# A change to a kernel

A Trainium2 kernel in raw Bass for eight cores. Each change is traced through the code before it is run; then its result is given, and at the end why.

## The inputs

From the reference program:

~~~python
kernel_name = 'mk_seq_preln_d1_jaxref_r8_61cbba'
_drawn_inputs = setup_inputs
def setup_inputs(seed: int=0):
    np.random.seed(seed)
    _w = jnp.asarray
    def _L0_attn_setup():
        import jax, jax.numpy as jnp
        import numpy as np
        B, S, D = (4, 256, 128)
        H, K = (16, 64)
        EPS = 0.001
        key = jax.random.key(seed)
        ks = jax.random.split(key, 11)
        s = 0.02
        return {'x': jax.random.normal(ks[0], (B, S, D), jnp.float32), 'Wq': jax.random.normal(ks[1], (D, H, K), jnp.float32) * s, 'bq': jnp.zeros((H, K), jnp.float32), 'Wk': jax.random.normal(ks[2], (D, H, K), jnp.float32) * s, 'bk': jnp.zeros((H, K), jnp.float32), 'Wv': jax.random.normal(ks[3], (D, H, K), jnp.float32) * s, 'bv': jnp.zeros((H, K), jnp.float32), 'Wo': jax.random.normal(ks[4], (H, K, D), jnp.float32) * s, 'bo': jnp.zeros((D,), jnp.float32), 'gamma': jnp.ones((D,), jnp.float32), 'beta': jnp.zeros((D,), jnp.float32)}
    _L0_attn_in = _L0_attn_setup()
    def _L0_ffn_setup():
        import jax, jax.numpy as jnp
        import numpy as np
        B, S, D = (4, 256, 128)
        EXP = 4
        H = EXP * D
        E = 8
        TOP_K = 2
        key = jax.random.key(seed)
        ks = jax.random.split(key, 8)
        scale1 = 1.0 / np.sqrt(D)
        scale2 = 1.0 / np.sqrt(H)
        x = jax.random.normal(ks[0], (B, S, D), dtype=jnp.float32)
        W1 = jax.random.uniform(ks[1], (E, D, H), jnp.float32, -scale1, scale1)
        b1 = jax.random.uniform(ks[2], (E, H), jnp.float32, -scale1, scale1)
        W2 = jax.random.uniform(ks[3], (E, H, D), jnp.float32, -scale2, scale2)
        b2 = jax.random.uniform(ks[4], (E, D), jnp.float32, -scale2, scale2)
        Wr = jax.random.uniform(ks[5], (D, E), jnp.float32, -scale1, scale1)
        br = jax.random.uniform(ks[6], (E,), jnp.float32, -scale1, scale1)
        return {'input_emb': x, 'W1': W1, 'b1': b1, 'W2': W2, 'b2': b2, 'Wr': Wr, 'br': br}
    _L0_ffn_in = _L0_ffn_setup()
    _d = {'L0_attn_x': _L0_attn_in['x'], 'L0_attn_Wq': _L0_attn_in['Wq'], 'L0_attn_bq': _L0_attn_in['bq'], 'L0_attn_Wk': _L0_attn_in['Wk'], 'L0_attn_bk': _L0_attn_in['bk'], 'L0_attn_Wv': _L0_attn_in['Wv'], 'L0_attn_bv': _L0_attn_in['bv'], 'L0_attn_Wo': _L0_attn_in['Wo'], 'L0_attn_bo': _L0_attn_in['bo'], 'L0_attn_gamma': _L0_attn_in['gamma'], 'L0_attn_beta': _L0_attn_in['beta'], 'L0_ffn_W1': _L0_ffn_in['W1'], 'L0_ffn_b1': _L0_ffn_in['b1'], 'L0_ffn_W2': _L0_ffn_in['W2'], 'L0_ffn_b2': _L0_ffn_in['b2'], 'L0_ffn_Wr': _L0_ffn_in['Wr'], 'L0_ffn_br': _L0_ffn_in['br']}
    _x0 = _d['L0_attn_x']
    _d['L0_attn_x'] = jax.random.normal(jax.random.fold_in(jax.random.key(seed), 1), (4, 1024, 128), dtype=_x0.dtype)
    del _x0
    return _d
def setup_inputs(seed=0):
    import zlib
    import numpy as np
    out = dict(_drawn_inputs(seed))
    spreads = {'L0_attn_bq': (0.0, 0.8),
     'L0_attn_bk': (0.0, 0.8),
     'L0_attn_bv': (0.0, 0.1),
     'L0_attn_bo': (0.0, 0.1),
     'L0_attn_gamma': (1.0, 0.2),
     'L0_attn_beta': (0.0, 0.1)}
    factors = {'L0_attn_Wq': 8.0,
     'L0_attn_Wk': 8.0,
     'L0_attn_Wv': 8.0,
     'L0_ffn_b1': 7.641,
     'L0_ffn_b2': 6.454}
    for name, (base, spread) in spreads.items():
        noise = np.random.default_rng([zlib.crc32(name.encode()), seed]).standard_normal(out[name].shape)
        drawn = base * np.exp(spread * noise) if base else spread * noise
        out[name] = jnp.asarray(drawn.astype(out[name].dtype))
    for name, factor in factors.items():
        out[name] = (out[name] * factor).astype(out[name].dtype)
    return out
~~~

## The kernel

This version passes the check below. Parts that the changes do not touch are left out, as marked.

~~~python
from contextlib import ExitStack
import numpy as np
import concourse.bass as bass
from concourse import mybir
ALU = mybir.AluOpType
ACT = mybir.ActivationFunctionType
AX = mybir.AxisListType
F32 = mybir.dt.float32
F16 = mybir.dt.float16
BF16 = mybir.dt.bfloat16
P = 128
CORES = 8
HEADS, HEAD = 16, 64
HK = HEADS * HEAD
EXPERTS, HIDDEN = 8, 512
PAIRS = HEADS // 2
KEYS, QUERIES = 1024, 512
KT, QT = KEYS // P, QUERIES // P
HALF = QUERIES // 2
HT = HALF // P
FC = HIDDEN // P
UNITS = EXPERTS * FC
ATTN_EPS, LN_EPS = 1e-3, 1e-5
SCALE = HEAD ** -0.5
HEADROOM = 8.0
# ... lines 26 to 28 left out
COLS = DUP0 + 4
G0, BETA0, BO0, BR0 = 0, P, 2 * P, 3 * P
ROWS = BR0 + EXPERTS
WF = 2 * P
SLOTS_STAGE = 4
LATE = 9
STEPS = 8
TOTAL = PAIRS * STEPS
LAG = 3
RING = 4
STACKS = 3
SPLIT = PAIRS - 2
def step_parts(g):
    p, s = divmod(g, STEPS)
    if p < SPLIT:
        return p, s // 4, range(2 * (s % 4), 2 * (s % 4) + 2), 0, QUERIES
    half, r = divmod(g - SPLIT * STEPS, STEPS)
    return SPLIT + r // 4, r // 2 % 2, range(4 * (r % 2), 4 * (r % 2) + 4), half * HALF, HALF
def closes(g):
    return step_parts(g)[2][-1] == KT - 1
CLOSING = [g for g in range(TOTAL) if closes(g)]
CLOSED = {(step_parts(g)[0], step_parts(g)[3] // HALF): n + 1 for n, g in enumerate(CLOSING)}
CLOSE_BANK = [6] * (2 * SPLIT) + [6, 5] * 3 + [6, 4]
FIRST_USE = {}
# ... lines 53 to 56 left out
FIRST = [(0, "k0"), (0, "q"), (0, "k1"), (1, "k0"), (1, "k1"), (1, "q"), (0, "v0")]
FIRST_BANK = [2, 3, 6, 7, 2, 3, 6]
BY_BANK6 = (0, "v1")
BY_POOL = FIRST[2:]
# ... lines 61 to 71 left out
CTX_BEHIND, LAST_USE = ("ctx", PAIRS - 1, 0), ("ctx", PAIRS - 1, 1)
PROJ = list(FIRST)
USES = [("proj",) + FIRST[3], ("rows", 0, 0)]
# ... lines 75 to 82 left out
PROJ_AT = {what: i for i, what in enumerate(PROJ)}
LOW_AT = {what: i for i, what in enumerate(what for what in PROJ if what not in BY_POOL)}
ROWS_AT = {what[1:]: i for i, what in enumerate(u for u in USES if u[0] == "rows")}
CTX_AT = {what[1:]: i for i, what in enumerate(u for u in USES if u[0] == "ctx")}
FIRST_MAX, NATURAL_MAX = 8, 6
NATURAL = set(range(NATURAL_MAX)) | set(range(8, 12))
MAX_DONE = [8, 8, 9, 10, 12, 14, 15, 16]
MAX_FASTER = 44
def max_tiles(g):
    def done(i):
        if i < 0:
            return FIRST_MAX
        return MAX_DONE[i] if i < STEPS else min(i + 9 + max(0, min(i - MAX_FASTER, 4)), 8 * PAIRS)
    return range(done(g - 1), done(g))
UNIT, UNIT_BEFORE = {}, {}
_last = {}
def _take(use, unit):
    UNIT[use], UNIT_BEFORE[use] = unit, _last.get(unit)
    _last[unit] = use
# ... lines 102 to 107 left out
def scores_first(g):
    return g == 1
def close_first(g):
    return g >= TOTAL - 4
def low_by_vector(g):
    return (STEPS <= g < MAX_FASTER and g % 4 == 3) or g in (53, 55, 56, 58, 60, 61, 63)
def lows_done(g, by_vector):
    return sum(1 for i in range(g + 1) if low_by_vector(i) == by_vector)
LOADS_BEHIND_ROWS = {STEPS - 2: (1, 2), 2 * STEPS - 3: (3, 4), 3 * STEPS - 3: (5, 6), 4 * STEPS - 3: (7, 8)}
LATE_STEP = {min(4 + 6 * i, 50): i for i in range(LATE)}
WARM = 20
WARM_BETWEEN = 3, 2
HLAG = 6
HBUF = 8
SLOTS = 2 * UNITS
LOGITS, LOGITS_SHIFTED, LOGITS_EXP, ROUTING = (2, 29), (3, 30), (4, 32), (6, 34)
ROUTING_REST, ROUTING_T, B2_TERM = (8, 35), (14, UNITS + 14), (16, UNITS + 16)
CONTEXT_LEFT, PAIR_BEFORE_LAST = {2: TOTAL - 2, 3: TOTAL - 1}, 4
LAST_CTX, LAST_OUT, NORM_B, RESIDUAL_B, NORMALISE_B, X2_B = 5, 8, 11, 17, 22, 25
X2_BANK = (3, 7)
HIGH_A, LOW_B, HIGH_C = 0, 32, 64
STACK_ROWS = HIGH_C + EXPERTS
ROUTING_STACK = HLAG + FC, 36
def hidden_low_by_vector(u):
    return u % 4 == 3
def hidden_lows(u, by_vector):
    return sum(1 for i in range(u + 1) if hidden_low_by_vector(i) == by_vector)
def build_program():
    nc = bass.Bass("TRN2", target_bir_lowering=False)
    dram = {}
    for name, shape in (("x", [P, KT, P]), ("w_first", [P, 3, WF]), ("w_rest", [P, 3, HK - WF]),
                        ("cols", [P, COLS]), ("rows", [1, ROWS]), ("wr", [P, EXPERTS]),
                        ("b2", [EXPERTS, P]), ("late", [LATE, P, HK])):
        dram[name] = nc.dram_tensor(name, shape, F32, kind="ExternalInput").ap()
    out = nc.dram_tensor("out", [P, QT, P], F32, kind="ExternalOutput").ap()
    stack = ExitStack()
    with stack:
        def sb(name, shape, dt):
            return stack.enter_context(nc.sbuf_tensor(name, shape, dt))
        def sem(name):
            return stack.enter_context(nc.semaphore(name))
        psum = stack.enter_context(nc.psum_tensor("psum", [P, 8, 512], F32))
        ident, ident16 = sb("ident", [P, P], F32), sb("ident16", [P, P], F16)
        xb = sb("xb", [P, KT, P], F32)
        xn = sb("xn", [P, KT, P], F32)
        xT_hi, xT_lo = sb("xT_hi", [P, KEYS], F16), sb("xT_lo", [P, KEYS], F16)
        cols = sb("cols_sb", [P, COLS], F32)
        rows = sb("rows_sb", [P, ROWS], F32)
        wr_sb, b2_sb = sb("wr_sb", [P, EXPERTS], F32), sb("b2_sb", [STACK_ROWS, P], F32)
        b2_stack = sb("b2_stack", [STACK_ROWS, P], F16)
        neg_half = sb("neg_half", [P, KT], F32)
        stage = sb("stage", [P, SLOTS_STAGE, HK], F32)
        w_hi, w_lo = sb("w_hi", [P, 3, HK], F16), sb("w_lo", [P, 3, HK], F16)
        late_hi, late_lo = sb("late_hi", [P, LATE, HK], F16), sb("late_lo", [P, LATE, HK], F16)
        st, mv = sb("st", [P, KT, 6], F32), sb("mv", [P, KT, 2], F32)
        var_eps, rstd = sb("var_eps", [P, KT], F32), sb("rstd", [P, KT], F32)
        q_nat, k_nat = sb("q_nat", [P, 2, 2, QUERIES], F16), sb("k_nat", [P, 2, 2, KEYS], F16)
        q_both = sb("q_both", [P, STACKS, 2, 2, QUERIES], F16)
        q_stack, q_max = q_both[:, :, :, 0, :], q_both[:, :, :, 1, :]
        k_stack = sb("k_stack", [P, STACKS, 2, KEYS], F16)
        k_one = sb("k_one", [P, STACKS, 2, KEYS], F16)
        v_ext = sb("v_ext", [P, 2, KT, 2, V1 + 1], F16)
        mcol, mrow = sb("mcol", [P, 2, 2, QT], F32), sb("mrow", [QT, 2, 2, P], F16)
        probs, probs_lo = sb("probs", [P, RING, 2 * 512], F32), sb("probs_lo", [P, RING, 2 * 512], F16)
        rden = sb("rden", [P, 2, QT], F32)
        ctx = sb("ctx", [P, 2, QT, P], F32)
        cT_hi, cT_lo = sb("cT_hi", [P, PAIRS, QUERIES], F16), sb("cT_lo", [P, PAIRS, QUERIES], F16)
        y = sb("y", [P, QT, P], F32)
        st2, mv2 = sb("st2", [P, QT, 6], F32), sb("mv2", [P, 2, QT, 2], F32)
        var_eps2, rstd2 = sb("var_eps2", [P, 2, QT], F32), sb("rstd2", [P, 2, QT], F32)
        x2 = sb("x2", [P, QT, P], F32)
        x2T = sb("x2T", [P, QUERIES], F32)
        x2_hi, x2_lo = sb("x2_hi", [P, QUERIES], F16), sb("x2_lo", [P, QUERIES], F16)
        lg, lg2, ex, rest, wsel, rt = (sb(n, [P, QT, EXPERTS], F32)
                                       for n in ("lg", "lg2", "ex", "rest", "wsel", "rt"))
        top, rs = sb("top", [P, QT, 8], F32), sb("rs", [P, 2, QT], F32)
        rt_stack, rT = sb("rt_stack", [P, QT, STACK_ROWS], F16), sb("rT", [STACK_ROWS, QUERIES], F16)
        h32, h_lo = sb("h32", [P, HBUF, HALF], F32), sb("h_lo", [P, HBUF, HALF], F16)
        def high_half(ap):
            return ap.bitcast(BF16).rearrange("p (n two) -> p n two", two=2)[:, :, 1]
        s_x = [sem(f"x_loaded{i}") for i in range(2)]
        s_w0, s_w0r = sem("pair0_kq_weights_loaded"), sem("other_first_weights_loaded")
        s_table = sem("act_table_used")
        s_w1 = [sem(f"rest_of_{n}_weights_loaded") for n in "kqv"]
        s_cols, s_small = sem("bias_cols_loaded"), sem("small_loaded")
        s_late = [sem(f"late_loaded{i}") for i in range(SLOTS_STAGE)]
        s_ident16, s_b2_clear, s_b2_high, s_b2_low = (sem(n) for n in ("ident16_ready", "b2_cleared", "b2_hi_ready",
                                                                       "b2_lo_ready"))
        s_stack_clear, s_rt_high, s_rt_stack = (sem(n) for n in ("routing_stack_cleared", "routing_hi_ready",
                                                                 "routing_stack_ready"))
        s_ident0, s_ident, s_half = sem("ident_cleared"), sem("ident_ready"), sem("neg_half_ready")
        s_ones, s_one = sem("ones_rows_ready"), sem("ones_columns_ready")
        s_var, s_rstd = sem("ln1_variance"), sem("ln1_rstd")
        s_xn = sem("ln1_tile_done")
        s_xT, s_xTh, s_xTl = sem("xT_in_psum"), sem("xT_hi_ready"), sem("xT_lo_ready")
        s_w0h, s_w0l = sem("w0_hi_ready"), sem("w0_lo_ready")
        s_wh, s_whp, s_wl = sem("w_hi_ready"), sem("w_hi_by_gpsimd"), sem("w_lo_ready")
        s_lwh, s_lwl = sem("late_hi_ready"), sem("late_lo_ready")
        s_bo, s_beta = sem("bo_added"), sem("beta_added")
        s_pj, s_phi, s_plo = sem("projected"), sem("projection_hi"), sem("projection_lo")
        s_c32, s_plp = sem("projection_float32"), sem("projection_lo_by_gpsimd")
        s_kq = [sem(f"stacks_placed{b}") for b in range(STACKS)]
        s_lo1 = [sem(f"second_stacks_placed{b}") for b in range(STACKS)]
# ... lines 211 to 229 left out
        def low_done(what):
            if what in BY_POOL:
                return s_plp, BY_POOL.index(what) + 1
            return s_plo, LOW_AT[what] + 1
        def projection_read(what):
            if what == (0, "k1"):
                return s_c32, 1
            return (s_phi, PROJ_AT[what] + 1) if what in BY_POOL else low_done(what)
        def unit_free(use):
            before = UNIT_BEFORE[use]
            return (s_exp, before[1] + 1) if before[0] == "scores" else (s_red, before[1] + 1)
        def unit_banks(use):
            return psum[:, 2 * UNIT[use]:2 * UNIT[use] + 2, :]
        def chunk32(k):
            return probs[:, 1 + k % 6 // 2, k % 2 * 512:(k % 2 + 1) * 512]
        def bank7_free(use):
            before = USES[USES.index(use) - 1]
            if before[0] == "proj":
                return projection_read(before[1:])
            if before[0] == "rows":
                return s_mr, ROWS_AT[before[1:]] + 1
            return s_ctl, CTX_AT[before[1:]] + 1
        def placed_before(pair):
            return pair // STACKS + 1
        def stacks_placed(pair):
            return s_kq[pair % STACKS], 16 * 8 * placed_before(pair)
        def second_stacks_placed(pair):
            return s_lo1[pair % STACKS], 16 * 2 * placed_before(pair)
        def proj_bank(i):
            if PROJ[i] == BY_BANK6:
                return 6
            return FIRST_BANK[i] if i < len(FIRST) else 7
        WHICH = {"k": 0, "q": 1, "v": 2}
        def ctx_queries(pair, half):
            return slice(0, QUERIES) if pair < SPLIT else slice(HALF * half, HALF * (half + 1))
        FIRST_PART = [(slice(0, 2), slice(P, WF)), (2, slice(0, WF))]
        def pair_bias(pair, piece):
            c = (BQ0 if piece[0] == "q" else BK0) + pair
            return cols[:, c:c + 1]
        def sync_program(sp):
            for i in range(2):
                sp.dma_start(xb[:, QT * i:QT * (i + 1), :], dram["x"][:, QT * i:QT * (i + 1), :]).then_inc(s_x[i], 16)
            sp.dma_start(stage[:, 0:2, 0:P], dram["w_first"][:, 0:2, 0:P]).then_inc(s_w0, 16)
            sp.dma_start(cols[:], dram["cols"]).then_inc(s_cols, 16)
            sp.dma_start(stage[:, 0:2, P:WF], dram["w_first"][:, 0:2, P:WF]).then_inc(s_w0r, 16)
            sp.dma_start(stage[:, 2, 0:WF], dram["w_first"][:, 2, :]).then_inc(s_w0r, 16)
            for n in range(3):
                sp.dma_start(stage[:, n, WF:HK], dram["w_rest"][:, n, :]).then_inc(s_w1[n], 16)
            def load_late(i):
                sp.dma_start(stage[:, (3 + i) % SLOTS_STAGE, :], dram["late"][i]).then_inc(s_late[(3 + i) % SLOTS_STAGE], 16)
# ... lines 280 to 285 left out
            def place_k_high(pair):
                b = pair % STACKS
                sp.wait_ge(s_phi, PROJ_AT[pair, "k1"] + 1)
                for h in range(2):
                    r = slice(h * HEAD, (h + 1) * HEAD)
                    sp.dma_start(k_stack[0:HEAD, b, h, :], k_nat[r, pair % 2, 0, :]).then_inc(s_kq[b], 16)
                    sp.dma_start(k_stack[HEAD:P, b, h, :], k_nat[r, pair % 2, 0, :]).then_inc(s_kq[b], 16)
            def place_k_low(pair):
                b = pair % STACKS
                if pair == 0:
                    sp.wait_ge(*low_done((0, "k0")))
                sp.wait_ge(*low_done((pair, "k1")))
                for h in range(2):
                    sp.dma_start(k_one[0:HEAD, b, h, :],
                                 k_nat[h * HEAD:(h + 1) * HEAD, pair % 2, 1, :]).then_inc(s_lo1[b], 16)
            def place_q_high(pair):
                b = pair % STACKS
                sp.wait_ge(s_phi, PROJ_AT[pair, "q"] + 1)
                for h in range(2):
                    high = q_nat[h * HEAD:(h + 1) * HEAD, pair % 2, 0, :].unsqueeze(1).to_broadcast([HEAD, 2, QUERIES])
                    sp.dma_start(q_both[0:HEAD, b, h, :, :], high).then_inc(s_kq[b], 16)
            def place_q_low(pair):
                b = pair % STACKS
                sp.wait_ge(*low_done((pair, "q")))
                for h in range(2):
                    sp.dma_start(q_stack[HEAD:P, b, h, :],
                                 q_nat[h * HEAD:(h + 1) * HEAD, pair % 2, 1, :]).then_inc(s_kq[b], 16)
# ... lines 313 to 320 left out
            for g in range(TOTAL):
# ... lines 322 to 331 left out
                if g in LOADS_BEHIND_ROWS:
                    sp.wait_ge(s_row[0], 16 * (use[1] + 1))
                    for i in LOADS_BEHIND_ROWS[g]:
                        if i < SLOTS_STAGE:
                            sp.wait_ge(s_wl, i + 2)
                        else:
                            sp.wait_ge(s_lwl, i - SLOTS_STAGE + 1)
                        load_late(i)
            for a in range(2):
                sp.wait_ge(s_cb, EXPERTS * (a + 1))
                sp.dma_start(out[:, HT * a:HT * (a + 1), :], xb[:, HT * a:HT * (a + 1), :]).then_inc(s_out[a], 16)
            for a in range(2):
                sp.wait_ge(s_out[a], 16)
        def project(pe, what):
# ... lines 346 to 358 left out
            else:
                c = slice(512, 1024) if piece[:2] == "k1" else slice(0, 512)
                pe.matmul(psum[:, bank, :], wh, xT_hi[:, c], start=True, stop=False)
                if what == (0, "k0"):
                    pe.wait_ge(s_w0l, 1)
                pe.matmul(psum[:, bank, :], wl, xT_hi[:, c], start=False, stop=False)
                if what in ((0, "k0"), (0, "k1")):
                    pe.wait_ge(s_xTl, 1 + int(piece[1]))
                ins = pe.matmul(psum[:, bank, :], wh, xT_lo[:, c], start=False, stop=True)
            ins.then_inc(s_pj, 1)
        def tensor_program(pe):
            pe.wait_ge(s_ident, 1)
            def keep_warm(n):
                for i in range(n):
                    pe.matmul(psum[:, 5, 0:P], ident[:], ident[:], start=True, stop=True)
            keep_warm(WARM)
            for i in range(2):
                for t in range(QT):
                    pe.wait_ge(s_xn, QT * i + t + 1)
                    ins = pe.transpose(psum[:, i, t * P:(t + 1) * P], xn[:, QT * i + t, :], ident[:])
                ins.then_inc(s_xT, 1)
                keep_warm(WARM_BETWEEN[i])
            def max_tile(m):
                pair, h, t = m // 8, m // 4 % 2, m % 4
                b = pair % STACKS
                if m in NATURAL:
                    pe.wait_ge(s_phi, PROJ_AT[pair, "k1" if pair == 0 else "q"] + 1)
                    r = slice(h * HEAD, (h + 1) * HEAD)
                    q, k = q_nat[r, pair, 0, :], k_nat[r, pair, 0, :]
                else:
                    pe.wait_ge(*stacks_placed(pair))
# ... lines 390 to 396 left out
            def rows_of_max(pair, h):
                pe.wait_ge(s_red, 8 * pair + 4 * h + 4)
                pe.wait_ge(*bank7_free(("rows", pair, h)))
                pe.transpose(psum[0:QT, 7, 0:P], mcol[:, pair % 2, h, :], ident[:]).then_inc(s_mt, 1)
            def transpose_ctx(pair, half, use):
                pe.wait_ge(s_ctx, CLOSED[pair, half])
                pe.wait_ge(*bank7_free(use))
                for t in range(QT) if pair < SPLIT else range(HT * half, HT * (half + 1)):
                    ins = pe.transpose(psum[:, 7, t * P:(t + 1) * P], ctx[:, pair % 2, t, :], ident[:])
                ins.then_inc(s_ct, 1)
# ... lines 407 to 430 left out
            def third_unit_free(pe):
                pe.wait_ge(s_red, 8 * PAIRS)
                pe.wait_ge(s_exp, 1 + max(g for g in range(TOTAL) if UNIT["scores", g] == 2))
# ... lines 434 to 486 left out
            def transpose_x2(a):
                pe.wait_ge(s_x2, a + 1)
                if a == 0:
                    pe.wait_ge(s_exp, TOTAL)
                else:
                    pe.wait_ge(s_ctl, len(CTX_AT))
                for t in range(HT):
                    ins = pe.transpose(psum[:, X2_BANK[a], t * P:(t + 1) * P], x2[:, HT * a + t, :], ident[:])
                ins.then_inc(s_x2t, 1)
            def first_projection(i):
                if i == 0:
                    pe.wait_ge(s_xTh, 1)
                if i == 2:
                    pe.wait_ge(s_xTh, 2)
                if FIRST[i] in ((1, "k0"), (0, "v0")):
                    pe.wait_ge(s_wl, 1 if FIRST[i][0] == 1 else 2)
                if FIRST_BANK[i] in FIRST_BANK[:i]:
                    before = max(j for j in range(i) if FIRST_BANK[j] == FIRST_BANK[i])
                    pe.wait_ge(*projection_read(FIRST[before]))
                project(pe, FIRST[i])
            for i in range(3):
                first_projection(i)
            max_tile(0)
            max_tile(1)
            first_projection(3)
            first_projection(4)
            max_tile(2)
            first_projection(5)
# ... lines 515 to 520 left out
            for g in range(TOTAL + 1):
# ... lines 522 to 524 left out
                if use and use[0] == "proj":
                    if use[1] == 2 and use[2] in ("k0", "q", "v0"):
                        pe.wait_ge(s_wl, 3 + WHICH[use[2][0]])
                    if use[1:] == BY_BANK6:
                        pe.wait_ge(*projection_read((0, "v0")))
# ... lines 530 to 563 left out
            def transpose_routing(a):
                pe.wait_ge(s_rt_stack, a + 1)
                pe.wait_ge(s_ident16, 1)
                for t in range(HT):
                    ins = pe.transpose(psum[0:STACK_ROWS, 6, t * P // 2:(t + 1) * P // 2].bitcast(F16),
                                       rt_stack[:, HT * a + t, :], ident16[:])
                ins.then_inc(s_rtt, 1)
            def b2_term(a):
                pe.wait_ge(s_rts, a + 1)
                pe.wait_ge(s_b2_low, 1)
                for t in range(HT):
                    ins = pe.matmul(psum[:, 6, t * P:(t + 1) * P], rT[:, (HT * a + t) * P:(HT * a + t + 1) * P],
                                    b2_stack[:], start=True, stop=True)
                ins.then_inc(s_b2, 1)
# ... lines 578 to 637 left out
                    transpose_routing(u // UNITS)
                if u in B2_TERM:
                    b2_term(u // UNITS)
                if u >= HLAG:
                    second_product(u - HLAG)
        def scalar_program(act):
            act.wait_ge(s_half, 1)
            nc.scalar.activation(rt[:, 0, :], neg_half[:], ACT.Copy).then_inc(s_table, 1)
            def first_weights_high(part):
                n, c = FIRST_PART[part]
                act.wait_ge(s_w0r, 32)
                nc.scalar.activation(w_hi[:, n, c], stage[:, n, c], ACT.Copy).then_inc(s_wh, 1)
            def x_high(i):
                act.wait_ge(s_xT, i + 1)
                nc.scalar.activation(xT_hi[:, i * 512:(i + 1) * 512], psum[:, i, :], ACT.Copy).then_inc(s_xTh, 1)
            def projection_high(what):
                i = PROJ_AT[what]
                pair, piece = what
                act.wait_ge(s_pj, i + 1)
                src = psum[:, proj_bank(i), :]
                bias = None
                if piece[0] != "v":
                    bias = pair_bias(pair, piece)
                if what == (0, "k1"):
                    nc.scalar.activation(k_nat[:, 0, 0, 512:1024], src, ACT.Identity, bias=bias).then_inc(s_phi, 1)
                    nc.scalar.activation(chunk32(0), src, ACT.Identity, bias=bias).then_inc(s_c32, 1)
                    return
                if what in BY_POOL:
                    k = BY_POOL.index(what)
                    if bias is None:
                        nc.scalar.activation(chunk32(k), src, ACT.Copy).then_inc(s_c32, 1)
                    else:
                        nc.scalar.activation(chunk32(k), src, ACT.Identity, bias=bias).then_inc(s_c32, 1)
                if piece[0] == "v":
                    c = int(piece[1])
                    if pair >= 2:
                        last = max(g for g in range(TOTAL) if step_parts(g)[0] == pair - 2)
                        act.wait_ge(s_pv, last + 1)
                    nc.scalar.activation(v_ext[:, pair % 2, 4 * c:4 * c + 4, :, 0:HEAD],
                                         src.rearrange("p (t h k) -> p t h k", t=4, h=2), ACT.Copy).then_inc(s_phi, 1)
                    return
                if pair >= 2:
                    act.wait_ge(*stacks_placed(pair - 2))
                if (pair, piece) == (2, "k0"):
                    act.wait_ge(s_mx, NATURAL_MAX)
                if (pair, piece) == (3, "k0"):
                    act.wait_ge(s_mx, 12)
                if piece == "q":
                    nc.scalar.activation(q_nat[:, pair % 2, 0, :], src, ACT.Identity, bias=bias).then_inc(s_phi, 1)
                else:
                    c = int(piece[1])
                    nc.scalar.activation(k_nat[:, pair % 2, 0, c * 512:(c + 1) * 512], src, ACT.Identity,
                                         bias=bias).then_inc(s_phi, 1)
            def rows_of_max(pair, h):
                i = ROWS_AT[pair, h]
                act.wait_ge(s_mt, i + 1)
                if pair >= 2:
                    act.wait_ge(s_row[h], 16 * (pair - 1))
                nc.scalar.activation(mrow[:, pair % 2, h, :], psum[0:QT, 7, 0:P], ACT.Copy,
                                     bias=HEADROOM / SCALE, scale=-1.0).then_inc(s_mr, 1)
                act.wait_ge(s_mr, i + 1)
                act.dma_start(q_max[HEAD:HEAD + 1, pair % STACKS, h, :], mrow[:, pair % 2, h, :]).then_inc(s_row[h], 16)
            def ctx_high(pair, half):
                q = ctx_queries(pair, half)
                act.wait_ge(s_ct, CTX_AT[pair, half] + 1)
                nc.scalar.activation(cT_hi[:, pair, q], psum[:, 7, q], ACT.Identity,
                                     bias=cols[:, BV0 + pair:BV0 + pair + 1]).then_inc(s_cth, 1)
            act.wait_ge(s_w0, 16)
            nc.scalar.activation(w_hi[:, 0:2, 0:P], stage[:, 0:2, 0:P], ACT.Copy).then_inc(s_w0h, 1)
            x_high(0)
            first_weights_high(0)
            x_high(1)
            first_weights_high(1)
            act.wait_ge(s_cols, 16)
            for i in range(6):
                projection_high(FIRST[i])
            rows_of_max(0, 0)
            projection_high(FIRST[6])
            def read_bank7(use):
                if use and use[0] == "proj":
                    projection_high(use[1:])
                elif use and use[0] == "rows":
                    rows_of_max(use[1], use[2])
                elif use and use[0] == "ctx":
                    ctx_high(use[1], use[2])
            for g in range(TOTAL):
                use = through_bank7(g)
                if not scores_first(g) and use != CTX_BEHIND:
                    read_bank7(use)
                act.wait_ge(s_S, g + 1)
                if g >= RING:
                    act.wait_ge(s_pv, g - RING + 1)
                elif g > 0:
                    act.wait_ge(s_plp, min(2 * g, len(BY_POOL)))
                nc.scalar.activation(probs[:, g % RING, :],
                                     unit_banks(("scores", g)).rearrange("p a b -> p (a b)"),
                                     ACT.Exp, scale=SCALE).then_inc(s_exp, 1)
                if scores_first(g) or use == CTX_BEHIND:
                    read_bank7(use)
                if g in LATE_STEP:
                    i = LATE_STEP[g]
                    act.wait_ge(s_late[(3 + i) % SLOTS_STAGE], 16 * (i // SLOTS_STAGE + 1))
                    nc.scalar.activation(late_hi[:, i, :], stage[:, (3 + i) % SLOTS_STAGE, :], ACT.Copy).then_inc(s_lwh, 1)
            def x2_high(a):
                act.wait_ge(s_x2t, a + 1)
                q = slice(a * HALF, (a + 1) * HALF)
                nc.scalar.activation(x2_hi[:, q], psum[:, X2_BANK[a], 0:HALF], ACT.Copy).then_inc(s_x2h, 1)
            def x2_full(a):
                q = slice(a * HALF, (a + 1) * HALF)
                act.wait_ge(s_x2l, a + 1)
                nc.scalar.activation(x2T[:, q], psum[:, X2_BANK[a], 0:HALF], ACT.Copy).then_inc(s_x2f, 1)
            def logits_exp(a):
                act.wait_ge(s_lgr, a + 1)
                tt = slice(HT * a, HT * (a + 1))
                nc.scalar.activation(ex[:, tt, :], lg2[:, tt, :], ACT.Exp).then_inc(s_le, 1)
            def routing_copy(a):
                act.wait_ge(s_rtt, a + 1)
                nc.scalar.activation(rT[:, a * HALF:(a + 1) * HALF], psum[0:STACK_ROWS, 6, 0:HALF // 2].bitcast(F16),
                                     ACT.Copy).then_inc(s_rts, 1)
# ... lines 757 to 759 left out
            for u in range(SLOTS):
                act.wait_ge(s_h, u + 1)
                if u >= HBUF:
                    act.wait_ge(s_w2, u - HBUF + 1)
                s = u % UNITS
                nc.scalar.activation(h32[:, u % HBUF, :], psum[:, u % 3, 0:HALF], ACT.Relu,
                                     bias=cols[:, B10 + s:B10 + s + 1]).then_inc(s_h32, 1)
                if u == LOGITS_EXP[0]:
                    logits_exp(0)
# ... lines 769 to 777 left out
        def gpsimd_program(pool):
            nc.gpsimd.memset(ident[:], 0.0).then_inc(s_ident0, 1)
            nc.gpsimd.memset(neg_half[:], -0.5).then_inc(s_half, 1)
            pool.wait_ge(s_ident0, 1)
            nc.gpsimd.affine_select(out=ident[:], in_=ident[:], compare_op=ALU.not_equal, fill=1.0, base=0,
                                    pattern=[[-1, P]], channel_multiplier=1).then_inc(s_ident, 1)
            pool.wait_ge(s_half, 1)
            pool.wait_ge(s_ident, 1)
            two_ones = float(np.array([1, 1], np.float16).view(np.float32)[0])
            for b in range(STACKS):
                nc.gpsimd.memset(k_one[HEAD:HEAD + 1, b, :, :].rearrange("p h k -> p (h k)").bitcast(F32),
                                 two_ones).then_inc(s_ones, 1)
            pool.wait_ge(s_ones, STACKS)
            def first_root(i):
                pool.wait_ge(s_var, i + 1)
                tt = slice(QT * i, QT * (i + 1))
                nc.gpsimd.tensor_tensor(rstd[:, tt], var_eps[:, tt], neg_half[:, tt], ALU.pow).then_inc(s_rstd, 1)
            def weights_high(n):
                pool.wait_ge(s_w1[n], 16)
                nc.gpsimd.tensor_copy(w_hi[:, n, WF:HK], stage[:, n, WF:HK]).then_inc(s_whp, 1)
            def first_weights_low(part):
                n, c = FIRST_PART[part]
                pool.wait_ge(s_wh, part + 1)
                nc.gpsimd.tensor_tensor(w_lo[:, n, c], stage[:, n, c], w_hi[:, n, c], ALU.subtract).then_inc(s_wl, 1)
            def weights_low(n):
                c = slice(WF, HK)
                pool.wait_ge(s_whp, 1 + n)
                nc.gpsimd.tensor_tensor(w_lo[:, n, c], stage[:, n, c], w_hi[:, n, c], ALU.subtract).then_inc(s_wl, 1)
            def projection_low(what):
                k = BY_POOL.index(what)
                pair, piece = what
                pool.wait_ge(s_c32, k + 1)
                pool.wait_ge(s_phi, PROJ_AT[what] + 1)
                if piece[0] == "v":
                    c = int(piece[1])
                    ve = v_ext[:, pair % 2, 4 * c:4 * c + 4, :, :]
                    nc.gpsimd.tensor_tensor(ve[:, :, :, HEAD + 1:V1],
                                            chunk32(k).rearrange("p (t h k) -> p t h k", t=4, h=2),
                                            ve[:, :, :, 0:HEAD], ALU.subtract).then_inc(s_plp, 1)
                    return
                nat, o = (q_nat[:, pair % 2], 0) if piece == "q" else (k_nat[:, pair % 2], int(piece[1]) * 512)
                nc.gpsimd.tensor_tensor(nat[:, 1, o:o + 512], chunk32(k), nat[:, 0, o:o + 512],
                                        ALU.subtract).then_inc(s_plp, 1)
            first_root(0)
            first_root(1)
            pool.wait_ge(s_w0l, 1)
            for part in range(2):
                first_weights_low(part)
            weights_high(0)
            weights_low(0)
            for what in BY_POOL[:4]:
                projection_low(what)
            weights_high(1)
            weights_low(1)
            projection_low(BY_POOL[4])
            def add_rows():
                pool.wait_ge(s_small, 80)
                nc.gpsimd.tensor_copy(ident16[:], ident[:]).then_inc(s_ident16, 1)
                nc.gpsimd.tensor_copy(b2_stack[:], b2_sb[:]).then_inc(s_b2_high, 1)
                pool.wait_ge(s_ident16, 1)
                pool.wait_ge(s_b2_high, 1)
                c = slice(HIGH_C, HIGH_C + EXPERTS)
                nc.gpsimd.tensor_tensor(b2_stack[c, :], b2_sb[c, :], b2_stack[c, :], ALU.subtract).then_inc(s_b2_low, 1)
                pool.wait_ge(s_b2_low, 1)
                pool.wait_ge(s_xT, 2)
                pool.wait_ge(s_xn, QT)
                own = slice(0, QT)
                nc.gpsimd.tensor_tensor(xn[:, own, :], xn[:, own, :],
                                        rows[:, BO0:BO0 + P].unsqueeze(1).to_broadcast([P, QT, P]), ALU.add).then_inc(s_bo, 1)
                nc.gpsimd.tensor_tensor(xb[:, own, :], xb[:, own, :],
                                        rows[:, BETA0:BETA0 + P].unsqueeze(1).to_broadcast([P, QT, P]),
                                        ALU.add).then_inc(s_beta, 1)
            def root(a, which):
                pool.wait_ge(s_v2, 2 * a + which + 1)
                tt = slice(HT * a, HT * (a + 1))
                nc.gpsimd.tensor_tensor(rstd2[:, which, tt], var_eps2[:, which, tt], neg_half[:, tt],
                                        ALU.pow).then_inc(s_r2, 1)
            for g in range(TOTAL):
# ... lines 856 to 859 left out
                if g == TOTAL - 2:
                    root(0, 1)
                    pool.wait_ge(s_x2, 1)
                if not low_by_vector(g):
                    pool.wait_ge(s_exp, g + 1)
                    p = probs[:, g % RING, :]
                    nc.gpsimd.tensor_tensor(probs_lo[:, g % RING, :], p, high_half(p), ALU.subtract).then_inc(s_lop, 1)
                if g == STEPS - 2:
                    weights_high(2)
                    weights_low(2)
                if g in LATE_STEP:
                    i = LATE_STEP[g]
                    pool.wait_ge(s_lwh, i + 1)
                    nc.gpsimd.tensor_tensor(late_lo[:, i, :], stage[:, (3 + i) % SLOTS_STAGE, :], late_hi[:, i, :],
                                            ALU.subtract).then_inc(s_lwl, 1)
            for u in range(SLOTS):
# ... lines 876 to 879 left out
                if not hidden_low_by_vector(u):
                    pool.wait_ge(s_h32, u + 1)
                    h = h32[:, u % HBUF, :]
                    nc.gpsimd.tensor_tensor(h_lo[:, u % HBUF, :], h, high_half(h), ALU.subtract).then_inc(s_hlp, 1)
        def vector_program(dve):
            links = [0]
            def link(ins):
                links[0] += 1
                ins.then_inc(s_ch, 1)
                dve.wait_ge(s_ch, links[0])
            def variance(tiles, st_, mv_, ve, eps):
                for t in tiles:
                    ins = nc.vector.bn_aggr(mv_[:, t, :], st_[:, t, :])
                link(ins)
                tt = slice(tiles[0], tiles[-1] + 1)
                return nc.vector.tensor_scalar(ve[:, tt], mv_[:, tt, 1], eps, None, ALU.add)
            nc.vector.memset(v_ext[:, :, :, :, HEAD:HEAD + 1], 1.0).then_inc(s_one, 1)
            nc.vector.memset(b2_sb[:], 0.0).then_inc(s_b2_clear, 1)
            nc.vector.memset(rt_stack[:], 0.0).then_inc(s_stack_clear, 1)
            def statistics(i):
                tiles = range(QT * i, QT * (i + 1))
                dve.wait_ge(s_x[i], 16)
                for t in tiles:
                    ins = nc.vector.bn_stats(st[:, t, :], xb[:, t, :])
                link(ins)
                variance(tiles, st, mv, var_eps, LN_EPS).then_inc(s_var, 1)
            def normalise(i):
                dve.wait_ge(s_rstd, i + 1)
                for t in range(QT * i, QT * (i + 1)):
                    nc.vector.tensor_scalar(xn[:, t, :], xb[:, t, :], mv[:, t, 0:1], rstd[:, t:t + 1],
                                            ALU.subtract, ALU.mult).then_inc(s_xn, 1)
            def x_low(i):
                dve.wait_ge(s_xTh, i + 1)
                c = slice(i * 512, (i + 1) * 512)
                nc.vector.tensor_tensor(xT_lo[:, c], psum[:, i, :], xT_hi[:, c], ALU.subtract).then_inc(s_xTl, 1)
            def projection_low(what):
                i = PROJ_AT[what]
                pair, piece = what
                dve.wait_ge(s_phi, i + 1)
                src = psum[:, proj_bank(i), :]
                if piece[0] == "v":
                    c = int(piece[1])
                    ve = v_ext[:, pair % 2, 4 * c:4 * c + 4, :, :]
                    nc.vector.tensor_tensor(ve[:, :, :, HEAD + 1:V1], src.rearrange("p (t h k) -> p t h k", t=4, h=2),
                                            ve[:, :, :, 0:HEAD], ALU.subtract).then_inc(s_plo, 1)
                    return
                if pair >= 2:
                    dve.wait_ge(*(stacks_placed if piece == "q" else second_stacks_placed)(pair - 2))
                if piece == "q":
                    hi, lo, bias = q_nat[:, pair % 2, 0, :], q_nat[:, pair % 2, 1, :], pair_bias(pair, piece)
                else:
                    o = slice(int(piece[1]) * 512, (int(piece[1]) + 1) * 512)
                    hi, lo, bias = k_nat[:, pair % 2, 0, o], k_nat[:, pair % 2, 1, o], pair_bias(pair, piece)
                nc.vector.scalar_tensor_tensor(lo, src, bias, hi, ALU.add, ALU.subtract).then_inc(s_plo, 1)
            def reduce_tile(m):
                pair, h, t = m // 8, m // 4 % 2, m % 4
                dve.wait_ge(s_mx, m + 1)
                if t == 0 and pair >= 2:
                    dve.wait_ge(s_mt, ROWS_AT[pair - 2, h] + 1)
                nc.vector.reduce_max(mcol[:, pair % 2, h, t:t + 1], unit_banks(("max", m)), AX.XY).then_inc(s_red, 1)
            def ctx_low(pair, half):
                q = ctx_queries(pair, half)
                dve.wait_ge(s_cth, CTX_AT[pair, half] + 1)
                nc.vector.scalar_tensor_tensor(cT_lo[:, pair, q], psum[:, 7, q], cols[:, BV0 + pair:BV0 + pair + 1],
                                               cT_hi[:, pair, q], ALU.add, ALU.subtract).then_inc(s_ctl, 1)
            def close_context(g):
# ... lines 946 to 952 left out
                nc.vector.reciprocal(rden[:, n % 2, 0:nt], ps[:, :, HEAD]).then_inc(s_rc, 1)
                dve.wait_ge(s_rc, n + 1)
                t0 = q0 // P
                nc.vector.tensor_tensor(ctx[:, pair % 2, t0:t0 + nt, h * HEAD:(h + 1) * HEAD], ps[:, :, 0:HEAD],
                                        rden[:, n % 2, 0:nt].unsqueeze(2).to_broadcast([P, nt, HEAD]),
                                        ALU.mult).then_inc(s_ctx, 1)
            def probs_low(g):
                dve.wait_ge(s_exp, g + 1)
                p = probs[:, g % RING, :]
                nc.vector.tensor_tensor(probs_lo[:, g % RING, :], p, high_half(p), ALU.subtract).then_inc(s_lod, 1)
            statistics(0)
            statistics(1)
            normalise(0)
            normalise(1)
            dve.wait_ge(s_w0h, 1)
            nc.vector.tensor_tensor(w_lo[:, 0:2, 0:P], stage[:, 0:2, 0:P], w_hi[:, 0:2, 0:P],
                                    ALU.subtract).then_inc(s_w0l, 1)
            x_low(0)
            x_low(1)
            dve.wait_ge(s_cols, 16)
            for i in range(2):
                projection_low(FIRST[i])
            for m in range(FIRST_MAX):
                reduce_tile(m)
            def attention_step(g):
                if g > 0:
                    for m in max_tiles(g - 1):
                        reduce_tile(m)
                use = through_bank7(g)
                if use and use[0] == "proj":
# ... lines 983 to 996 left out
            def attn_norm(a):
# ... lines 998 to 1000 left out
                nc.vector.tensor_tensor(y[:, tt, :], psum[:, 4 + a, 0:HALF].rearrange("p (t d) -> p t d", t=HT),
                                        xn[:, tt, :], ALU.add).then_inc(s_y, 1)
                dve.wait_ge(s_y, a + 1)
                for t in range(HT * a, HT * (a + 1)):
# ... lines 1005 to 1025 left out
            def normalise2(a):
                dve.wait_ge(s_r2, 2 * a + 2)
                for t in range(HT * a, HT * (a + 1)):
                    ins = nc.vector.tensor_scalar(x2[:, t, :], xb[:, t, :], mv2[:, 1, t, 0:1], rstd2[:, 1, t:t + 1],
                                                  ALU.subtract, ALU.mult)
                ins.then_inc(s_x2, 1)
            def x2_low(a):
                dve.wait_ge(s_x2h, a + 1)
                q = slice(a * HALF, (a + 1) * HALF)
                nc.vector.tensor_tensor(x2_lo[:, q], psum[:, X2_BANK[a], 0:HALF], x2_hi[:, q],
                                        ALU.subtract).then_inc(s_x2l, 1)
# ... lines 1037 to 1047 left out
            def routing(a):
                tiles = range(HT * a, HT * (a + 1))
                dve.wait_ge(s_le, a + 1)
                for t in tiles:
                    ins = nc.vector.max(top[:, t, :], ex[:, t, :])
                link(ins)
            def routing_rest(a):
# ... lines 1055 to 1065 left out
                nc.vector.tensor_tensor(rt[:, tt, :], wsel[:, tt, :], rs[:, 1, tt].unsqueeze(2).to_broadcast(wide),
                                        ALU.mult).then_inc(s_rt, 1)
            def routing_stack(a):
                tt = slice(HT * a, HT * (a + 1))
                dve.wait_ge(s_stack_clear, 1)
                dve.wait_ge(s_rt, a + 1)
                high = rt_stack[:, tt, HIGH_A:HIGH_A + EXPERTS]
                nc.vector.tensor_copy(rt_stack[:, tt, HIGH_C:HIGH_C + EXPERTS], rt[:, tt, :])
                nc.vector.tensor_copy(high, rt[:, tt, :]).then_inc(s_rt_high, 1)
                dve.wait_ge(s_rt_high, a + 1)
                nc.vector.tensor_tensor(rt_stack[:, tt, LOW_B:LOW_B + EXPERTS], rt[:, tt, :], high,
                                        ALU.subtract).then_inc(s_rt_stack, 1)
            def add_b2(a):
                tt = slice(HT * a, HT * (a + 1))
                dve.wait_ge(s_b2, a + 1)
                dve.wait_ge(s_cb, EXPERTS * a + 2)
                nc.vector.tensor_tensor(xb[:, tt, :], psum[:, 6, 0:HALF].rearrange("p (t d) -> p t d", t=HT),
                                        xb[:, tt, :], ALU.add).then_inc(s_acc, 1)
            def add_expert(ge):
                a, e = divmod(ge, EXPERTS)
# ... lines 1086 to 1097 left out
            def hidden_low(u):
                dve.wait_ge(s_h32, u + 1)
                h = h32[:, u % HBUF, :]
                nc.vector.tensor_tensor(h_lo[:, u % HBUF, :], h, high_half(h), ALU.subtract).then_inc(s_hlv, 1)
# ... lines 1102 to 1144 left out
        with nc.Block() as block:
            @block.sync
            def _(sp):
                sync_program(sp)
            @block.scalar
            def _(act):
                scalar_program(act)
            @block.gpsimd
            def _(pool):
                gpsimd_program(pool)
            @block.tensor
            def _(pe):
                tensor_program(pe)
            @block.vector
            def _(dve):
                vector_program(dve)
    return nc
def kernel(L0_attn_x, L0_attn_Wq, L0_attn_bq, L0_attn_Wk, L0_attn_bk, L0_attn_Wv, L0_attn_bv, L0_attn_Wo,
# ... lines 1163 to 1165 left out
    def columns(b):
        return np.asarray(b).reshape(-1, P).T
# ... lines 1168 to 1171 left out
    twice = [np.tile(np.asarray(b)[h], 2)[:, None] for b in (L0_attn_bk, L0_attn_bq) for h in range(2)]
# ... lines 1173 to 1189 left out
~~~

## The check

Each version is built for the chip and then run in the instruction-level simulator with its race detector on. The run must end, and the outputs must be finite and agree with the reference within bounds. A version can fail by a data race, a semaphore race, a deadlock, NaN or inf, wrong values, a read of memory that it has not written, or a refusal by the build. The simulator fills memory that was never written with NaN and refuses most reads of bytes that still belong to an earlier tile.

## Change 1, to the kernel above

~~~diff
--- before.py
+++ after.py
@@ -125,6 +125,7 @@
 CONTEXT_LEFT, PAIR_BEFORE_LAST = {2: TOTAL - 2, 3: TOTAL - 1}, 4
 LAST_CTX, LAST_OUT, NORM_B, RESIDUAL_B, NORMALISE_B, X2_B = 5, 8, 11, 17, 22, 25
 X2_BANK = (3, 7)
+BY_SCALAR = (range(0, QT), range(KT - 2, KT))
 HIGH_A, LOW_B, HIGH_C = 0, 32, 64
 STACK_ROWS = HIGH_C + EXPERTS
 ROUTING_STACK = HLAG + FC, 36
@@ -161,6 +162,7 @@
         late_hi, late_lo = sb("late_hi", [P, LATE, HK], F16), sb("late_lo", [P, LATE, HK], F16)
         st, mv = sb("st", [P, KT, 6], F32), sb("mv", [P, KT, 2], F32)
         var_eps, rstd = sb("var_eps", [P, KT], F32), sb("rstd", [P, KT], F32)
+        minus_mean, shift = sb("minus_mean", [P, KT], F32), sb("shift", [P, KT], F32)
         q_nat, k_nat = sb("q_nat", [P, 2, 2, QUERIES], F16), sb("k_nat", [P, 2, 2, KEYS], F16)
         q_both = sb("q_both", [P, STACKS, 2, 2, QUERIES], F16)
         q_stack, q_max = q_both[:, :, :, 0, :], q_both[:, :, :, 1, :]
@@ -195,6 +197,7 @@
                                                                        "b2_lo_ready"))
         s_stack_clear, s_rt_high, s_rt_stack = (sem(n) for n in ("routing_stack_cleared", "routing_hi_ready",
                                                                  "routing_stack_ready"))
+        s_minus, s_shift, s_xn_act = sem("minus_mean_ready"), sem("shift_ready"), sem("tokens_by_scalar")
         s_ident0, s_ident, s_half = sem("ident_cleared"), sem("ident_ready"), sem("neg_half_ready")
         s_ones, s_one = sem("ones_rows_ready"), sem("ones_columns_ready")
         s_var, s_rstd = sem("ln1_variance"), sem("ln1_rstd")
@@ -374,7 +377,12 @@
             keep_warm(WARM)
             for i in range(2):
                 for t in range(QT):
-                    pe.wait_ge(s_xn, QT * i + t + 1)
+                    tile = QT * i + t
+                    by_scalar = [n for part in BY_SCALAR for n in part]
+                    if tile in by_scalar:
+                        pe.wait_ge(s_xn_act, 1 + by_scalar.index(tile))
+                    else:
+                        pe.wait_ge(s_xn, tile - QT + 1)
                     ins = pe.transpose(psum[:, i, t * P:(t + 1) * P], xn[:, QT * i + t, :], ident[:])
                 ins.then_inc(s_xT, 1)
                 keep_warm(WARM_BETWEEN[i])
@@ -499,7 +507,7 @@
                 if i == 2:
                     pe.wait_ge(s_xTh, 2)
                 if FIRST[i] in ((1, "k0"), (0, "v0")):
-                    pe.wait_ge(s_wl, 1 if FIRST[i][0] == 1 else 2)
+                    pe.wait_ge(s_wl, 1 if FIRST[i][0] == 1 else 3)
                 if FIRST_BANK[i] in FIRST_BANK[:i]:
                     before = max(j for j in range(i) if FIRST_BANK[j] == FIRST_BANK[i])
                     pe.wait_ge(*projection_read(FIRST[before]))
@@ -647,6 +655,13 @@
                 n, c = FIRST_PART[part]
                 act.wait_ge(s_w0r, 32)
                 nc.scalar.activation(w_hi[:, n, c], stage[:, n, c], ACT.Copy).then_inc(s_wh, 1)
+            def normalise_by_scalar(i):
+                act.wait_ge(s_x[i], 16)
+                act.wait_ge(s_rstd, i + 1)
+                act.wait_ge(s_shift, i + 1)
+                for t in BY_SCALAR[i]:
+                    nc.scalar.activation(xn[:, t, :], xb[:, t, :], ACT.Identity, bias=shift[:, t:t + 1],
+                                         scale=rstd[:, t:t + 1]).then_inc(s_xn_act, 1)
             def x_high(i):
                 act.wait_ge(s_xT, i + 1)
                 nc.scalar.activation(xT_hi[:, i * 512:(i + 1) * 512], psum[:, i, :], ACT.Copy).then_inc(s_xTh, 1)
@@ -704,12 +719,16 @@
                                      bias=cols[:, BV0 + pair:BV0 + pair + 1]).then_inc(s_cth, 1)
             act.wait_ge(s_w0, 16)
             nc.scalar.activation(w_hi[:, 0:2, 0:P], stage[:, 0:2, 0:P], ACT.Copy).then_inc(s_w0h, 1)
+            normalise_by_scalar(0)
+            first_weights_high(0)
             x_high(0)
-            first_weights_high(0)
+            normalise_by_scalar(1)
             x_high(1)
+            act.wait_ge(s_cols, 16)
+            for i in range(3):
+                projection_high(FIRST[i])
             first_weights_high(1)
-            act.wait_ge(s_cols, 16)
-            for i in range(6):
+            for i in range(3, 6):
                 projection_high(FIRST[i])
             rows_of_max(0, 0)
             projection_high(FIRST[6])
@@ -792,6 +811,11 @@
                 pool.wait_ge(s_var, i + 1)
                 tt = slice(QT * i, QT * (i + 1))
                 nc.gpsimd.tensor_tensor(rstd[:, tt], var_eps[:, tt], neg_half[:, tt], ALU.pow).then_inc(s_rstd, 1)
+            def first_shift(i):
+                pool.wait_ge(s_rstd, i + 1)
+                tt = slice(QT * i, QT * (i + 1))
+                pool.wait_ge(s_minus, i + 1)
+                nc.gpsimd.tensor_tensor(shift[:, tt], minus_mean[:, tt], rstd[:, tt], ALU.mult).then_inc(s_shift, 1)
             def weights_high(n):
                 pool.wait_ge(s_w1[n], 16)
                 nc.gpsimd.tensor_copy(w_hi[:, n, WF:HK], stage[:, n, WF:HK]).then_inc(s_whp, 1)
@@ -818,13 +842,13 @@
                 nat, o = (q_nat[:, pair % 2], 0) if piece == "q" else (k_nat[:, pair % 2], int(piece[1]) * 512)
                 nc.gpsimd.tensor_tensor(nat[:, 1, o:o + 512], chunk32(k), nat[:, 0, o:o + 512],
                                         ALU.subtract).then_inc(s_plp, 1)
-            first_root(0)
-            first_root(1)
-            pool.wait_ge(s_w0l, 1)
-            for part in range(2):
-                first_weights_low(part)
+            for i in range(2):
+                first_root(i)
+                first_shift(i)
+            first_weights_low(0)
             weights_high(0)
             weights_low(0)
+            first_weights_low(1)
             for what in BY_POOL[:4]:
                 projection_low(what)
             weights_high(1)
@@ -840,7 +864,7 @@
                 nc.gpsimd.tensor_tensor(b2_stack[c, :], b2_sb[c, :], b2_stack[c, :], ALU.subtract).then_inc(s_b2_low, 1)
                 pool.wait_ge(s_b2_low, 1)
                 pool.wait_ge(s_xT, 2)
-                pool.wait_ge(s_xn, QT)
+                pool.wait_ge(s_xn_act, QT)
                 own = slice(0, QT)
                 nc.gpsimd.tensor_tensor(xn[:, own, :], xn[:, own, :],
                                         rows[:, BO0:BO0 + P].unsqueeze(1).to_broadcast([P, QT, P]), ALU.add).then_inc(s_bo, 1)
@@ -903,9 +927,11 @@
                     ins = nc.vector.bn_stats(st[:, t, :], xb[:, t, :])
                 link(ins)
                 variance(tiles, st, mv, var_eps, LN_EPS).then_inc(s_var, 1)
-            def normalise(i):
-                dve.wait_ge(s_rstd, i + 1)
-                for t in range(QT * i, QT * (i + 1)):
+                tt = slice(QT * i, QT * (i + 1))
+                nc.vector.tensor_scalar(minus_mean[:, tt], mv[:, tt, 0], -1.0, None, ALU.mult).then_inc(s_minus, 1)
+            def normalise():
+                dve.wait_ge(s_rstd, 2)
+                for t in range(QT, BY_SCALAR[1][0]):
                     nc.vector.tensor_scalar(xn[:, t, :], xb[:, t, :], mv[:, t, 0:1], rstd[:, t:t + 1],
                                             ALU.subtract, ALU.mult).then_inc(s_xn, 1)
             def x_low(i):
@@ -962,11 +988,10 @@
                 nc.vector.tensor_tensor(probs_lo[:, g % RING, :], p, high_half(p), ALU.subtract).then_inc(s_lod, 1)
             statistics(0)
             statistics(1)
-            normalise(0)
-            normalise(1)
             dve.wait_ge(s_w0h, 1)
             nc.vector.tensor_tensor(w_lo[:, 0:2, 0:P], stage[:, 0:2, 0:P], w_hi[:, 0:2, 0:P],
                                     ALU.subtract).then_inc(s_w0l, 1)
+            normalise()
             x_low(0)
             x_low(1)
             dve.wait_ge(s_cols, 16)
~~~

### Trace

1. The hunks in order.
 - `BY_SCALAR` = tiles 0..3 and 6..7.
 - New SBUF tiles `minus_mean` and `shift`, each [128, 8] fp32.
 - New semaphores `s_minus`, `s_shift`, `s_xn_act`.
 - PE waits before the x transposes split between `s_xn_act` and `s_xn`.
 - The PE wait for (0, "v0") goes from `s_wl` 2 to 3.
 - ACT gains `normalise_by_scalar`; its opening order changes and `first_weights_high(1)` moves behind three projections.
 - Pool gains `first_shift`, loses `pool.wait_ge(s_w0l, 1)`, and runs `weights_high(0)`/`weights_low(0)` before `first_weights_low(1)`.
 - `add_rows` waits on `s_xn_act` instead of `s_xn`.
 - DVE writes `minus_mean`; `normalise` shrinks to two tiles and moves behind the `w_lo` subtraction.

2. Space. The total is close to the limit, so it is added in bytes per partition.
 - `ident` to `xT_lo`: 512+256+4096+4096+4096 = 13056.
 - `cols` (about 60 columns), `rows`, `wr_sb`, `b2_sb`, `b2_stack`, `neg_half`: about 240+1568+32+512+256+32, running 15696.
 - `stage` 16384, `w_hi`/`w_lo` 12288, `late_hi`/`late_lo` 36864: 81232.
 - Statistics 320, `q_nat`/`k_nat` 12288, `q_both`, `k_stack`, `k_one` 12288 each: 130704.
 - `v_ext` 8320 (`V1` taken as 129 from the 64-wide slice), `mcol`/`mrow` 1088, `probs` pair 24576, `rden` 32, `ctx` 4096, `cT` pair 16384: about 185200.
 - `y`, the second norm, the x2 group, routing tiles, `rt_stack`, `rT`: about 10940. `h32` and `h_lo` 12288: about 208430.
 The Trainium skill's page on SBUF gives about 208 KiB usable, 212992 bytes. The growth is 2 × 32 bytes, so some 4.4 KiB remains. The line defining `COLS` is partly left out, but padding of two small tiles does not close that gap.

3. Tile counts. `by_scalar` = [0,1,2,3,6,7]. PE tile 0 waits `s_xn_act` 1, tile 3 waits 4, tile 6 waits 5, tile 7 waits 6. Tiles 4 and 5 wait `s_xn` at `tile - QT + 1` = 1 and 2. DVE runs `range(QT, BY_SCALAR[1][0])` = 4, 5, giving exactly two increments. ACT gives 4 and then 2. Every tile is written once and each wait names its own writer. ACT and DVE queues are strict FIFO, so the n-th increment belongs to the n-th tile.

4. Are the operands of the ACT normalisation ready? It reads `xb` after `s_x[i]`, `rstd` after `s_rstd` i+1, and `shift` after `s_shift` i+1. `shift[:, tt]` is Pool's product of `minus_mean` and `rstd`. Pool waits `s_rstd` for its own preceding root and `s_minus` for DVE, so the missing barrier between Q7 instructions is covered by a semaphore. DVE's `minus_mean` reads `mv[:, tt, 0]` behind `link(ins)` in `variance`, which waits for the last `bn_aggr`. All columns 0..3, then 4..7, are written before use. Bias and scale as [128,1] pointers are legal: the Trainium skill's ScalarE page allows per-partition pointer operands for both. The formula is rstd·x − mean·rstd, equal to the old one up to fp32 rounding.

5. Does the new start deadlock? ACT: `s_w0`, `w_hi` pair 0, tiles 0..3 (needs Pool's root and shift 0, which need DVE statistics 0 only), `first_weights_high(0)` (needs two DMAs that SP issues without a wait), `x_high(0)`. DVE after both statistics waits `s_w0h` 1, already raised before ACT's first normalisation, then `s_rstd` 2. Pool's second root needs `s_var` 2, and Pool's first shift needs only DVE. PE then transposes 4 and 5 after DVE, 6 and 7 after `normalise_by_scalar(1)`, which ACT runs after `x_high(0)`; the transposes of half 0 have all they need earlier. No cycle.

6. Does moving `first_weights_high(1)` behind `projection_high(FIRST[0..2])` close a loop? Those three need `s_pj` 1..3. PE's (0,"k0"), (0,"q"), (0,"k1") need `s_xTh` 1 and 2, `s_w0l`, `s_xTl` 1 and 2, all independent of weight part 1; lines 346-358 of `project` are left out, but their text is unchanged. `projection_high` for these pieces waits on no Pool result. Pool's `first_weights_low(1)` waits `s_wh` 2, raised next. PE's v0 waits `s_wl` 3; meanwhile ACT performs FIRST[3..5], which need part 0 only, and PE waits `s_wl` 1 for (1,"k0"). `rows_of_max(0, 0)` on ACT needs maxima, and ACT reaches it only behind `first_weights_high(1)`. Chain closed without a cycle.

7. The reordered `s_wl`: 1 = part 0, 2 = `weights_low(0)`, 3 = part 1, 4 = `weights_low(1)`, 5 = `weights_low(2)`. Could an old consumer now pass too soon? Pair 2 k0 waits 3, q waits 4, v0 waits 5: each at least covers its own weights. (0,"v0") waits 3, hence part 1 in both `w_lo` and, through `s_wh` 2, `w_hi`. Late loads 1, 2, 3 go to slots 0, 1, 2 and wait 3, 4, 5: slot 0 is done at 2, slot 1 at 4, slot 2 at 5. All suffice.

8. The removed `s_w0l` wait also ordered DVE's read of `stage[:, 0:2, 0:P]` before `s_wl`, and so before the late DMA overwrites those slots. Is that order lost? At the first late loads SP also waits `s_row[0]`; that DMA follows ACT's `s_mr`, which follows PE's `s_mt`, and PE waited `s_w0l` 1 inside (0,"k0") earlier in its program. So DVE's read still precedes the overwrite. Pool's own `w_lo` columns P:WF are disjoint from DVE's 0:P, so no write conflict remains.

9. `add_rows` overwrites `xn[:, 0:4]` and `xb[:, 0:4]`. It now waits `s_xn_act` 4, so ACT has read `xb` and written tiles 0..3; increments 5 and 6 come later in the FIFO. `s_xT` 2 covers the PE reads. DVE's `bn_stats` reads of `xb` come before `s_var`, which Pool waited for. Tiles 4 and 5 lie outside `own`. The later DVE use of `xn` in `attn_norm` is partly left out and unchanged.

10. PSUM: ACT reads bank 0 while PE fills bank 1, and DVE's `x_low(0)` still waits `s_xTh` 1. `FIRST_BANK` reuse waits are untouched: (0,"v0") on bank 6 waits `s_c32` 1, raised by ACT in its first three projections. Bank order is unaffected.

11. Weighing: no fault found. The riskiest access is the late DMA into `stage` after the loss of `pool.wait_ge(s_w0l, 1)`; `sp.wait_ge(s_row[0], 16 * (use[1] + 1))` closes it through PE's `s_w0l` wait. The renumbered `s_wl` is matched by the changed v0 wait. The forecast is a pass.

Verdict before the run: it passes the check (chance of passing: 90 in 100).

### Result

The version passed the check. It also gave the right result on a Trainium2 chip.

## Why change 1 passed

A near version failed with a data race:

~~~text
RaceCondition: Single-core race (core 0)
READ(w_hi) without proper synchronization with prior op WRITE(w_hi) which is Activation instruction #16, but this READ is only synchronized with Activation instructions through #15.
Prior Instruction I-239 : ACT Activation out=[dt.float16@w_hi_set+2048:[[3072, 128], [1, 256]]] in=[dt.float32@stage_set+2048:[[4096, 128], [1, 256]], 0, 1, 0] func=ActivationFunctionType.Copy  update:S[w_hi_ready]++1
[cut]
~~~

From that version to this one:

~~~diff
--- before.py
+++ after.py
@@ -508,5 +508,5 @@
                     pe.wait_ge(s_xTh, 2)
                 if FIRST[i] in ((1, "k0"), (0, "v0")):
-                    pe.wait_ge(s_wl, 1 if FIRST[i][0] == 1 else 2)
+                    pe.wait_ge(s_wl, 1 if FIRST[i][0] == 1 else 3)
                 if FIRST_BANK[i] in FIRST_BANK[:i]:
                     before = max(j for j in range(i) if FIRST_BANK[j] == FIRST_BANK[i])
~~~

The change renumbers `s_wl`. Pool now runs `first_weights_low(0)`, `weights_low(0)`, `first_weights_low(1)`, so part 1, the v columns 0:WF of `w_hi[:, 2]` and `w_lo[:, 2]`, is announced by count 3 and no longer by count 2. PE's projection of `(0, "v0")` reads from those columns. The line that keeps it right is `pe.wait_ge(s_wl, 1 if FIRST[i][0] == 1 else 3)`.

The chain is ACT's `first_weights_high(1)`, which raises `s_wh` to 2, then Pool's `pool.wait_ge(s_wh, part + 1)`, then the third `s_wl` increment, then PE.

The near version differs only in that number, 2. There the count is met by `weights_low(0)`, behind which stands only `s_wh` 1. The message fits: the unsynchronised write is a Copy of 256 columns at `w_hi_set+2048`, an offset of 2 × HK elements (the source in `stage` has the same offset), so row 2, updating `w_hi_ready`: `first_weights_high(1)`. The message is cut before it names the reader, but the one line that differs changes only the wait before PE's (0, "v0") projection, and with 3 there the run has no race. Coverage stopped at Activation #15, one short of #16: in ACT's new order the instruction just before it is the float32 copy of (0, "k1"), whose `s_c32` count PE awaits before (0, "v0") reuses bank 6.

The deciding rule comes from the code: a shared counter covers a piece only at that piece's place in the producer's order.

The trace in hindsight. Step 7 decided it: it recounted `s_wl` as 1 part 0, 2 `weights_low(0)`, 3 part 1, and checked (0,"v0") against 3, reaching `w_hi` through `s_wh` 2. That is the near version's fault exactly. Step 2 rested on an estimate of `COLS`, whose `DUP0` is left out, and took `V1` from the width of a slice; the build accepted the space. Step 6 leaned on partly unprinted `project`; the `s_w0l` wait that step 8 uses is printed for (0, "k0"). The run ended without a race or deadlock, which settles that doubt for the simulator; the right result on the chip agrees.

To carry over. When a change reorders the increments of a counter shared by several pieces, recompute for every waiter which piece each count now covers, and follow the count back to every buffer the waiter reads, here `w_hi` as well as `w_lo`.
